# Convolution, normalised QKV, multi-head attention, projection and an MLP in fp32

A Trainium2 kernel in raw Bass, and a series of changes to it. Each change is traced through the code, then its result is given.

The kernel runs as stages, each a block in which every engine has its own instruction queue and all ordering between queues is by hand-written semaphore counts. Operands are split into a rounded high part and a low remainder, and the products are summed from both parts. The convolution walks 96 channel groups through three rotating slots and multiplies by banded tap matrices, while `SplitWeights` prepares a later stage's weights beside it. Attention walks 32 heads of 54 steps with two halves of `q`, `k_hi`, `k_lo` and `v`, and `products` trails `scores` by `LAG = 4` steps. The MLP walks six chunks per batch image, and each chunk's input is split into `x_hi` and `x_lo` ahead of its use.

## The inputs

The reference program's inputs, by name, type and shape:

~~~text
x: float32 [4, 384, 48, 48]
L0_conv_conv_w: float32 [384, 1, 7, 7]
L0_conv_bn_gamma: float32 [384]
L0_conv_bn_beta: float32 [384]
L0_conv_bn_mean: float32 [384]
L0_conv_bn_var: float32 [384]
L0_conv_ln_gamma: float32 [384]
L0_conv_ln_beta: float32 [384]
L0_conv_qkv_w: float32 [1152, 384]
L0_conv_qkv_b: float32 [1152]
L0_conv_proj_w: float32 [384, 384]
L0_conv_proj_b: float32 [384]
L1_conv_dw_w: float32 [384, 1, 7, 7]
L1_conv_dw_b: float32 [384]
L1_conv_ln_g: float32 [384]
L1_conv_ln_b: float32 [384]
L1_conv_w1: float32 [384, 1536]
L1_conv_b1: float32 [1536]
L1_conv_grn_g: float32 [1536]
L1_conv_grn_b: float32 [1536]
L1_conv_w2: float32 [1536, 384]
L1_conv_b2: float32 [384]
~~~

## The kernel

This version passes the check below. Parts that the changes do not touch are left out, as marked.

~~~python
from contextlib import ExitStack
from itertools import product
import numpy as np
import concourse.bass as bass
from concourse import mybir
from concourse.alu_op_type import AluOpType as ALU
F32 = mybir.dt.float32
F32R = mybir.dt.float32r
ACT = mybir.ActivationFunctionType
AX = mybir.AxisListType
B, C, H, W = 4, 384, 48, 48
N = H * W
P = 128
CT = C // P
HEADS, HD = 8, 48
CHUNK = 384
NCH = N // CHUNK
FH = 4 * C
FT = FH // P
PR, PW = 8, 4
PS = PR * PW
PC = P // PS
PG = C // PC
RB, WB = H // PR, W // PW
RUN = RB * WB
TALL = (RB + 1) * WB
TAPS = 6 * PS
KS = 7
LATE = KS // 2
HALF_S = PS // 2
HALF_N = HALF_S * RUN
EARLY_S = LATE * PW
PIECES_0, PIECES_1 = 2, 1
assert HALF_N == 3 * CHUNK and EARLY_S < HALF_S
def f32(ap):
    return ap.bitcast(F32)
def f32r(ap):
    return ap.bitcast(F32R)
def shared_consts(nc, ctx):
    ident = ctx.enter_context(nc.sbuf_tensor("ident", [P, P], F32))
    ones = ctx.enter_context(nc.sbuf_tensor("ones", [P, P], F32))
    made = ctx.enter_context(nc.semaphore("consts_made"))
    with nc.Block() as block:
        @block.gpsimd
        def _(pool):
            pool.memset(ident[:], 0.0).then_inc(made, 1)
            pool.memset(ones[:], 1.0).then_inc(made, 1)
            pool.wait_ge(made, 2)
            pool.affine_select(out=ident[:], in_=ident[:], compare_op=ALU.not_equal, fill=1.0, base=0,
                               pattern=[[-1, P]], channel_multiplier=1).then_inc(made, 1)
    return ident, ones
def half_pieces(n):
    return ((HALF_S, PS, WB),) if n % 2 else ((0, EARLY_S, 0), (EARLY_S, HALF_S, WB))
def at_least(eng, sem, count):
    if not isinstance(count, int) or count > 0:
        eng.wait_ge(sem, count)
class SplitWeights:
    PIECE = 1152
    def __init__(self, nc, held, staged, tag, *sources):
        self.sources = sources
        widths = [w.shape[1] for w in sources]
        self.hi = [held.enter_context(nc.sbuf_tensor(f"{tag}_hi{n}", [P, w], F32R)) for n, w in enumerate(widths)]
        self.lo = [held.enter_context(nc.sbuf_tensor(f"{tag}_lo{n}", [P, w], F32R)) for n, w in enumerate(widths)]
        self.raw = [staged.enter_context(nc.sbuf_tensor(f"{tag}_raw{n}", [P, w], F32)) for n, w in enumerate(widths)]
        self.arrived = held.enter_context(nc.semaphore(f"{tag}_arrived"))
        self.rounded = held.enter_context(nc.semaphore(f"{tag}_rounded"))
        self.ready = held.enter_context(nc.semaphore(f"{tag}_ready"))
        self.cuts = [(n, slice(at, at + self.PIECE)) for n, w in enumerate(widths) for at in range(0, w, self.PIECE)]
    def load(self, sp):
        for raw, src in zip(self.raw, self.sources):
            sp.dma_start(raw[:], src).then_inc(self.arrived, 16)
    def round(self, act, i):
        n, cut = self.cuts[i]
        if i == 0:
            act.wait_ge(self.arrived, 16 * len(self.sources))
        act.activation(self.hi[n][:, cut], self.raw[n][:, cut], ACT.Copy).then_inc(self.rounded, 1)
    def low(self, dve, i):
        n, cut = self.cuts[i]
        dve.wait_ge(self.rounded, i + 1)
        dve.tensor_tensor(self.lo[n][:, cut], self.raw[n][:, cut], f32(self.hi[n][:, cut]), ALU.subtract).then_inc(self.ready, 1)
def conv_stage(nc, tag, src, taps, affine, dst, beside, nb=B):
    BESIDE_AT = {8 * (i + 1): i for i in range(len(beside.cuts))}
    assert max(BESIDE_AT) < PG
    with ExitStack() as ctx:
        def sb(name, shape, dt=F32):
            return ctx.enter_context(nc.sbuf_tensor(f"{tag}_{name}", shape, dt))
        def psum(name, shape):
            return ctx.enter_context(nc.psum_tensor(f"{tag}_{name}", shape, F32))
        def sem(name):
            return ctx.enter_context(nc.semaphore(f"{tag}_{name}"))
# ... lines 91 to 114 left out
        steps_bn = 4 if batch_norm else 2
        def groups(eng, body):
            for g in range(PG):
                body(g, g % 3)
# ... lines 119 to 122 left out
        def uses(g, k):
            return (g - k) // 3
        block = ctx.enter_context(nc.Block())
        @block.sync
        def _(sp):
            def load(g):
                k, use = g % 3, g // 3
                at_least(sp, x_lo_made, g - 2)
                sp.dma_start(x_raw[:, k].rearrange("p b r w -> p b (r w)"), src_v[g]).then_inc(x_in[k], 16)
                at_least(sp, band_lo_made, g - 2)
                if g < 3:
                    sp.wait_ge(raw_zeroed, g + 1)
                for c in range(PC):
                    rows = slice(c * PS, (c + 1) * PS)
                    sp.dma_start(band_raw[rows, k, c].rearrange("p o s -> p (o s)"), taps[g, rows]).then_inc(tap_in[k], 16)
            load(0)
            sp.dma_start(par[:], affine).then_inc(par_in, 16)
            load(1)
            load(2)
            beside.load(sp)
            for g in range(3, PG):
                load(g)
            for k in range(3):
                sp.wait_ge(stored[k], PG // 3 * 16)
        @block.scalar
        def _(act):
            def band(g, k):
                act.wait_ge(tap_in[k], (uses(g, k) + 1) * PC * 16)
                at_least(act, conv_done, g - 2)
                act.activation(band_hi[:, k], band_raw[:, k].rearrange("p c o s -> p o c s"), ACT.Copy).then_inc(band_hi_made, 1)
            def finish(g, k):
                act.wait_ge(conv_done, g + 1)
                at_least(act, stored[k], uses(g, k) * 16)
# ... lines 156 to 161 left out
            def body(g, k):
                if within(g + 1):
                    band(g + 1, (k + 1) % 3)
                if not isinstance(g, int) or g >= 2:
                    store(g - 2, (k + 1) % 3)
                act.wait_ge(x_in[k], uses(g, k) * 16 + 16)
                at_least(act, conv_done, g - 2)
                act.activation(inner(x_hi, k), x_raw[:, k].rearrange("p b r w -> p w r b"), ACT.Copy).then_inc(x_hi_made, 1)
                if g >= 1:
                    finish(g - 1, (k + 2) % 3)
                if g in BESIDE_AT:
                    beside.round(act, BESIDE_AT[g])
# ... lines 174 to 184 left out
        def _(dve):
            def band(g, k):
                dve.wait_ge(band_hi_made, g + 1)
                at_least(dve, conv_done, g - 2)
                dve.tensor_tensor(band_lo[:, k], band_raw[:, k].rearrange("p c o s -> p o c s"), f32(band_hi[:, k]), ALU.subtract).then_inc(band_lo_made, 1)
            def body(g, k):
                at_least(dve, conv_done, g - 2)
                dve.wait_ge(x_hi_made, g + 1)
                dve.tensor_tensor(inner(x_lo, k), x_raw[:, k].rearrange("p b r w -> p w r b"), f32(inner(x_hi, k)),
                                  ALU.subtract).then_inc(x_lo_made, 1)
                if within(g + 1):
                    band(g + 1, (k + 1) % 3)
                if g - 1 in BESIDE_AT:
                    beside.low(dve, BESIDE_AT[g - 1])
            dve.memset(eps_bn[:], 1e-5)
            dve.memset(f32(x_hi[:]), 0.0).then_inc(zeroed, 1)
            dve.memset(f32(x_lo[:]), 0.0).then_inc(zeroed, 1)
            dve.wait_ge(par_in, 16)
            if batch_norm:
                dve.wait_ge(bn_sd, 1)
                dve.reciprocal(tmp[:, 1], tmp[:, 0]).then_inc(bn_dve, 1)
                dve.wait_ge(bn_dve, 1)
                dve.tensor_tensor(scale[:], par[:, 0], tmp[:, 1], ALU.mult).then_inc(bn_dve, 1)
                dve.wait_ge(bn_dve, 2)
                dve.tensor_tensor(tmp[:, 2], par[:, 2], scale[:], ALU.mult).then_inc(bn_dve, 1)
                dve.wait_ge(bn_dve, 3)
                dve.tensor_tensor(shift[:], par[:, 1], tmp[:, 2], ALU.subtract).then_inc(bn_dve, 1)
            else:
                dve.memset(scale[:], 1.0).then_inc(bn_dve, 1)
                dve.tensor_copy(shift[:], par[:, 0]).then_inc(bn_dve, 1)
            dve.wait_ge(zeroed, 2)
            band(0, 0)
            groups(dve, body)
        @block.gpsimd
        def _(pool):
            for k in range(3):
                pool.memset(band_raw[:, k], 0.0).then_inc(raw_zeroed, 1)
                pool.wait_ge(raw_zeroed, k + 1)
        @block.tensor
        def _(pe):
            def body(g, k):
                pe.wait_ge(band_hi_made, g + 1)
                pe.wait_ge(x_lo_made, g + 1)
                at_least(pe, res_made, g - 2)
                for j, (mat, x) in enumerate(((band_hi, x_hi), (band_hi, x_lo), (band_lo, x_hi))):
                    if j == 2:
                        pe.wait_ge(band_lo_made, g + 1)
                    for o in range(2):
                        for e in range(3):
                            last = pe.matmul(acc[:, k, 0:nb * (RB + 1) * WB],
                                             mat[:, k, (1 - o) * 3 + 2 - e].rearrange("p c s -> p (c s)"),
                                             x[:, k, e:e + WB, o:o + RB + 1, :].rearrange("p w r b -> p w (r b)"),
                                             start=j == 0 and o == 0 and e == 0, stop=j == 2 and o == 1 and e == 2)
                last.then_inc(conv_done, 1)
            groups(pe, body)
def qkv_stage(nc, ident, x, local, ln_g, ln_b, w, qb, kb, q_outs, k_outs, v_out, nb=B):
    S = nb * NCH
    NT = CHUNK // P
    OUTS = NT + 2 * CT
    with ExitStack() as ctx:
        def sb(name, shape, dt=F32):
            return ctx.enter_context(nc.sbuf_tensor(f"n_{name}", shape, dt))
        def psum(name, shape):
            return ctx.enter_context(nc.psum_tensor(f"n_{name}", shape, F32))
        def sem(name):
            return ctx.enter_context(nc.semaphore(f"n_{name}"))
# ... lines 251 to 286 left out
        L_PARTS = (PIECES_0 * CT * 16, PIECES_1 * CT * 16)
        block = ctx.enter_context(nc.Block())
        def chunks(eng, body):
            for it in range(NCH):
                body(it, it)
# ... lines 292 to 300 left out
        def _(sp):
# ... lines 302 to 311 left out
            local_half(0)
            sp.dma_start(gam[:], ln_g.rearrange("(t p) -> p t", p=P), allow_slow_non_contiguous=True).then_inc(par_in, 16)
            sp.dma_start(bet[:], ln_b.rearrange("(t p) -> p t", p=P), allow_slow_non_contiguous=True).then_inc(par_in, 16)
            for i, src in ((0, qb), (1, kb)):
                sp.dma_start(qk_bias[:, i], src.rearrange("(t p) -> p t", p=P), allow_slow_non_contiguous=True).then_inc(par_in, 16)
            for it in range(S + 3):
                if 1 <= it < S:
# ... lines 319 to 340 left out
        def _(dve):
# ... lines 342 to 352 left out
            def inverse(u):
                dve.wait_ge(sd_made, u + 1)
                dve.reciprocal(rstd[:], sd[:]).then_inc(rs_made, 1)
                at_least(dve, to_ch, (u - 3) * CT)
                dve.wait_ge(rs_made, u + 1)
            def normal(which, j, t):
                dve.tensor_scalar(nrm[:, which, j % 2, t], ps_tok[:, t, 0:C], mv[:, t, 0:1], rstd[:, t:t + 1],
                                  ALU.subtract, ALU.mult).then_inc(normed, 1)
            def v_low(s, j, t):
                if t == 0:
# ... lines 363 to 411 left out
        def _(act):
# ... lines 413 to 421 left out
            def v_high(s, j, t):
# ... lines 423 to 425 left out
                act.activation(f32r(v[:, j % 2, t, :, 0, :]), slot(j, t).rearrange("p (h d) -> p h d", d=HD),
                               ACT.Copy).then_inc(v_hi_made, 1)
            def k_high(s, j, t):
                if t == 0:
# ... lines 430 to 432 left out
            def high(n, m, t):
                act.wait_ge(full_made, n * CT + t + 1)
                act.activation(hi[:, m, t], full[:, m, t], ACT.Copy).then_inc(hi_made, 1)
            def body(it, j):
                s, n = it - 2, it - 1
# ... lines 438 to 468 left out
                if ends:
                    at_least(act, q_stored, (s - 1) * 32)
                    for t in range(CT):
                        act.wait_ge(out_taken, s * OUTS + NT + CT + t + 1)
                        act.activation(q_hi[:, k, t], q_full[:, k, t], ACT.Copy).then_inc(q_hi_made, 1)
            chunks(act, body)
        @block.gpsimd
        def _(pool):
            def body(it, j):
                s, n = it - 2, it - 1
                k, m = j % 2, (j + 1) % 2
                if earlier(it, 1):
                    at_least(pool, out_done, (n - 1) * OUTS)
                    for t in range(CT):
                        pool.wait_ge(hi_made, n * CT + t + 1)
                        pool.tensor_tensor(lo[:, m, t], full[:, m, t], f32(hi[:, m, t]), ALU.subtract).then_inc(lo_made, 1)
                if earlier(it, 2):
                    at_least(pool, q_stored, (s - 1) * 32)
                    for t in range(CT):
                        pool.wait_ge(q_hi_made, s * CT + t + 1)
                        pool.tensor_tensor(q_lo[:, k, t], q_full[:, k, t], f32(q_hi[:, k, t]), ALU.subtract).then_inc(q_lo_made, 1)
            chunks(pool, body)
        @block.tensor
        def _(pe):
            def tokens(u, src, first):
                at_least(pe, normed, u * NT)
                for t in range(NT):
# ... lines 496 to 523 left out
            def body(it, j):
                s, n = it - 2, it - 1
                if now(it):
                    pe.wait_ge(x_in, it * 16 + 16)
                    tokens(it * 2, xc[:, j % 2], 0)
                if earlier(it, 2):
                    if it == 2:
                        pe.wait_ge(w.ready, len(w.cuts))
                    pe.wait_ge(hi_made, s * CT + CT)
                    pe.wait_ge(lo_made, s * CT + CT)
                    outs(s, j, range(NT))
                if earlier(it, 1):
                    at_least(pe, l_full_made, n * CT)
                    channels(n * 2, 0, (j + 1) % 2)
                if now(it):
                    half = j // 3
                    pe.wait_ge(l_in[half], (it // NCH + 1) * L_PARTS[half])
                    tokens(it * 2 + 1, lc[:, half], j % 3 * CHUNK)
                if earlier(it, 2):
                    outs(s, j, range(NT, NT + CT))
                if earlier(it, 1):
                    pe.wait_ge(full_made, n * CT + CT)
                    channels(n * 2 + 1, 1, (j + 1) % 2)
                if earlier(it, 2):
                    outs(s, j, range(NT + CT, OUTS))
            chunks(pe, body)
def attend_stage(nc, ident, q_in, k_in, v_in, out, nb=B):
    NHEAD = nb * HEADS
    KT = N // P
    PAIRS = KT // 2
    STEPS = NCH * PAIRS
    LAG = 4
    SLOTS = 6
    QT = N // P
    HQ = QT // 2
    UNITS = QT * (NCH // 2)
    assert UNITS == STEPS and (2 * STEPS) % SLOTS == 0
    ROW = 2 * HD
    KB = 64
    MROW = KB + HD
    MAX_FROM = 12
    FOLD_0_AT = MAX_FROM + UNITS // 2 + 1
    FOLD_1_AT = MAX_FROM + 1
    TURN_LAG = 4
    MADE = 7
    AHEAD = STEPS - MAX_FROM
    HALF = STEPS // 2
    COMB_AT = {PAIRS * c + PAIRS - 1 + LAG + 2: c for c in range(NCH)}
    LO_DVE = [n for n in range(STEPS) if n % 2 == 1]
    ON_DVE = {n: i for i, n in enumerate(LO_DVE)}
    ON_POOL = {n: i for i, n in enumerate(n for n in range(STEPS) if n not in ON_DVE)}
    with ExitStack() as ctx:
        def sb(name, shape, dt=F32):
            return ctx.enter_context(nc.sbuf_tensor(f"a_{name}", shape, dt))
        def psum(name, shape):
            return ctx.enter_context(nc.psum_tensor(f"a_{name}", shape, F32))
        def sem(name):
            return ctx.enter_context(nc.semaphore(f"a_{name}"))
# ... lines 582 to 597 left out
        ps_m = psum("ps_m", [P, 2, 512])
        ps_x = psum("ps_x", [P, 512])
        q_k_hi_in, k_lo_in, v_in_sem = sem("q_k_hi_in"), sem("k_lo_in"), sem("v_arrived")
        made_pool, made_dve, made_k_lo = sem("made_pool"), sem("made_dve"), sem("made_k_lo")
        mx_done = [sem("mx_done_even"), sem("mx_done_odd")]
        mx_red = [sem("mx_red_even"), sem("mx_red_odd")]
        mx_fin = sem("mx_fin")
# ... lines 605 to 613 left out
        out_v = out.rearrange("b (c t p) (h d) -> b h c p t d", p=P, t=3, d=HD)
        def wait_lo(eng, h, n):
            if n in ON_POOL:
                at_least(eng, lo_pool, h * len(ON_POOL) + ON_POOL[n] + 1)
# ... lines 618 to 623 left out
        def bodies(body, eng):
            body(-1, 1, main=False, prev=False, nxt=True)
            body(0, 0, main=True, prev=False, nxt=True)
            for h in range(1, NHEAD - 1):
                body(h, h % 2, main=True, prev=True, nxt=True)
            body(NHEAD - 1, 1, main=True, prev=True, nxt=False)
            body(NHEAD, 0, main=False, prev=True, nxt=False)
        def max_bank(h, u):
            if isinstance(h, int) and h == 0 and u < AHEAD and u % 3:
                return ps_s[:, u % 3 - 1, :, 0:CHUNK]
            return ps_m[:, :, 0:CHUNK]
        def max_unit(h, par, n, main, nxt):
            if n >= MAX_FROM and nxt:
                return h + 1, 1 - par, n - MAX_FROM
            if n < MAX_FROM and main:
                return h, par, n + STEPS - MAX_FROM
            return None
        block = ctx.enter_context(nc.Block())
        @block.sync
        def _(sp):
            def load(g):
                b, h = g // HEADS, g % HEADS
                sp.wait_ge(q_k_hi_in, g * 64)
                at_least(sp, s_done, (g - 1) * STEPS)
                if g == 1:
                    sp.wait_ge(made_dve, MADE)
                for first_row, src in ((0, qh_v), (KB, ql_v)):
                    sp.dma_start(f32(k_hi[first_row:first_row + HD, g % 2]), kh_v[b, h]).then_inc(q_k_hi_in, 16)
                    sp.dma_start(f32(q[first_row:first_row + HD, g % 2]), src[b, h]).then_inc(q_k_hi_in, 16)
                sp.wait_ge(k_lo_in, g * 32)
                if g == 1:
                    sp.wait_ge(made_k_lo, 4)
                for first_row in (0, KB):
                    sp.dma_start(f32(k_lo[first_row:first_row + HD, g % 2]), kl_v[b, h]).then_inc(k_lo_in, 16)
                sp.wait_ge(v_in_sem, g * 16)
                at_least(sp, o_done, (g - 1) * STEPS)
                sp.dma_start(f32(v[:, g % 2, :, 0:ROW]), v_v[b, h]).then_inc(v_in_sem, 16)
            sp.wait_ge(made_dve, 4)
            sp.dma_start(f32(k_hi[0:HD, 0]), kh_v[0, 0]).then_inc(q_k_hi_in, 16)
            sp.dma_start(f32(q[0:HD, 0]), qh_v[0, 0]).then_inc(q_k_hi_in, 16)
            sp.wait_ge(made_k_lo, 2)
            sp.dma_start(f32(k_lo[0:HD, 0]), kl_v[0, 0]).then_inc(k_lo_in, 16)
            sp.dma_start(f32(v[:, 0, :, 0:ROW]), v_v[0, 0]).then_inc(v_in_sem, 16)
            def row(h, half):
                sp.wait_ge(row_out, h * 2 + half + 1)
# ... lines 669 to 685 left out
            store(NHEAD - 1, NCH - 1)
            sp.wait_ge(stored, NHEAD * NCH * 16)
        @block.gpsimd
        def _(pool):
            for g in range(2):
                pool.memset(f32(k_lo[32:64, g]), 0.0).then_inc(made_k_lo, 1)
                pool.memset(f32(k_lo[96:128, g]), 0.0).then_inc(made_k_lo, 1)
                pool.wait_ge(made_k_lo, g * 2 + 2)
            pool.memset(comb[:], 0.0).then_inc(made_pool, 1)
            pool.wait_ge(made_pool, 1)
            pool.affine_select(out=comb[:, 0:HD], in_=comb[:, 0:HD], compare_op=ALU.not_equal, fill=1.0, base=0,
                               pattern=[[-1, HD]], channel_multiplier=1).then_inc(made_pool, 1)
            pool.wait_ge(made_pool, 2)
            pool.affine_select(out=comb[:], in_=comb[:], compare_op=ALU.not_equal, fill=1.0, base=-HD,
                               pattern=[[-1, HD + 1]], channel_multiplier=1).then_inc(made_pool, 1)
            def body(h, par, main, prev, nxt):
                for n in range(STEPS):
                    if main and n in ON_POOL:
                        pool.wait_ge(e_hi_made, h * STEPS + n + 1)
                        at_least(pool, o_done, h * STEPS + n - SLOTS + 1)
                        e = slot(par, n)
                        pool.tensor_tensor(e_lo[:, e], e_full[:, e], f32(e_hi[:, e]), ALU.subtract).then_inc(lo_pool, 1)
            bodies(body, pool)
        @block.scalar
        def _(act):
            def hi_of(h, par, n):
                act.wait_ge(e_made, h * STEPS + n + 1)
                at_least(act, o_done, h * STEPS + n - SLOTS + 1)
                act.activation(e_hi[:, slot(par, n)], e_full[:, slot(par, n)], ACT.Copy).then_inc(e_hi_made, 1)
            def take_out(h, c):
                act.wait_ge(o_done, h * STEPS + PAIRS * (c + 1))
                at_least(act, comb_done, h * NCH + c - 1)
                act.activation(o_t[:, c % 2], ps_o[0:ROW + 1, 0:CHUNK], ACT.Copy).then_inc(o_out, 1)
            def row_of_maxima(h, par, half):
                act.wait_ge(row_turned, h * 2 + half + 1)
                at_least(act, row_in[half], h * 16)
                act.activation(f32r(mx_row[:, half]), ps_x[0:HQ, 0:P], ACT.Copy, scale=-1.0).then_inc(row_out, 1)
            act.wait_ge(made_dve, 4)
            act.dma_start(f32(k_hi[KB:KB + HD, 0]), kh_v[0, 0]).then_inc(q_k_hi_in, 16)
            act.dma_start(f32(q[KB:KB + HD, 0]), ql_v[0, 0]).then_inc(q_k_hi_in, 16)
            act.wait_ge(made_k_lo, 2)
            act.dma_start(f32(k_lo[KB:KB + HD, 0]), kl_v[0, 0]).then_inc(k_lo_in, 16)
            def body(h, par, main, prev, nxt):
                for n in range(STEPS):
                    c, r = divmod(n - LAG - 1, PAIRS)
                    if main and n >= LAG + PAIRS and r == PAIRS - 1:
                        take_out(h, c)
                    if prev and n == LAG:
                        take_out(h - 1, NCH - 1)
                    if main:
                        act.wait_ge(s_done, h * STEPS + n + 1)
                        p_h, p_n = back(h, n, SLOTS)
                        if prev or n >= SLOTS:
                            wait_lo(act, p_h, p_n)
                        act.activation(e_full[:, slot(par, n)], ps_s[:, n % 2, :, 0:CHUNK], ACT.Exp,
                                       scale=float(HD) ** -0.5).then_inc(e_made, 1)
                        if n >= 1:
                            hi_of(h, par, n - 1)
                    if n == 0 and prev:
                        hi_of(h - 1, 1 - par, STEPS - 1)
                    if nxt and n == FOLD_0_AT + TURN_LAG:
                        row_of_maxima(h + 1, 1 - par, 0)
                    if main and n == FOLD_1_AT + TURN_LAG:
                        row_of_maxima(h, par, 1)
            bodies(body, act)
        @block.vector
        def _(dve):
            dve.memset(f32(v[:, :, :, ROW:ROW + 1]), 1.0).then_inc(made_dve, 1)
            for g in range(2):
                dve.memset(f32(q[32:64, g]), 0.0).then_inc(made_dve, 1)
                dve.memset(f32(k_hi[32:64, g]), 1.0).then_inc(made_dve, 1)
                dve.memset(f32(k_hi[96:128, g]), 1.0).then_inc(made_dve, 1)
            def lo_of(h, par, n):
                dve.wait_ge(e_hi_made, h * STEPS + n + 1)
                at_least(dve, o_done, h * STEPS + n - SLOTS + 1)
                e = slot(par, n)
                dve.tensor_tensor(e_lo[:, e], e_full[:, e], f32(e_hi[:, e]), ALU.subtract).then_inc(lo_dve, 1)
            def maxima(h, par, u):
                t, pair = divmod(u, NCH // 2)
# ... lines 765 to 775 left out
            def normalise(h, c):
# ... lines 777 to 782 left out
                dve.tensor_tensor(o_tok[:, c % 2], sums[:, :, 0:HD],
                                  r_sum[:, c % 2, :].unsqueeze(2).to_broadcast([P, 3, HD]), ALU.mult).then_inc(o_made, 1)
            def body(h, par, main, prev, nxt):
                for n in range(STEPS):
                    unit = max_unit(h, par, n, main, nxt)
                    if unit is not None:
                        maxima(*unit)
                    if prev and n < 2 and n - 2 + STEPS in ON_DVE:
                        lo_of(h - 1, 1 - par, n - 2 + STEPS)
                    if main and n >= 2 and n - 2 in ON_DVE:
                        lo_of(h, par, n - 2)
                    if main and n in COMB_AT:
                        normalise(h, COMB_AT[n])
                    if prev and n + STEPS in COMB_AT:
                        normalise(h - 1, COMB_AT[n + STEPS])
                    if nxt and n == FOLD_0_AT:
                        fold(h + 1, 1 - par, 0)
                    if main and n == FOLD_1_AT:
                        fold(h, par, 1)
            bodies(body, dve)
        @block.tensor
        def _(pe):
            pe.wait_ge(made_pool, 3)
            pe.wait_ge(made_dve, MADE)
            pe.wait_ge(made_k_lo, 4)
            free = [None]
            def take_ps_x(sem_, count):
                if free[0] is not None:
                    at_least(pe, *free[0])
                free[0] = (sem_, count)
            def maxima(h, par, u):
                t, pair = divmod(u, NCH // 2)
                if u == 0:
                    pe.wait_ge(q_k_hi_in, (h + 1) * 64)
                held = u - 3 if isinstance(h, int) and h == 0 and u < AHEAD else u - 1
                at_least(pe, mx_red[held % 2], h * HALF + held // 2 + 1)
# ... lines 819 to 841 left out
            def products(h, par, n):
                c, r = divmod(n, PAIRS)
                if n == 0:
                    pe.wait_ge(v_in_sem, (h + 1) * 16)
                if r == 0:
                    at_least(pe, o_out, h * NCH + c)
                pe.wait_ge(e_hi_made, h * STEPS + n + 1)
                wait_lo(pe, h, n)
                for j, part in enumerate((e_hi, e_lo)):
                    for t in range(2):
                        last = pe.matmul(ps_o[0:ROW + 1, 0:CHUNK], v[:, par, 2 * r + t, 0:ROW + 1], part[:, slot(par, n), t],
                                         start=r == 0 and j == 0 and t == 0, stop=r == PAIRS - 1 and j == 1 and t == 1)
                last.then_inc(o_done, 1)
# ... lines 855 to 861 left out
            def turn(h, par, half):
                take_ps_x(row_out, h * 2 + half + 1)
                pe.wait_ge(mx_fin, h * 2 + half + 1)
                pe.transpose(ps_x[0:HQ, 0:P], mx[:, par, half * HQ:(half + 1) * HQ], ident[:]).then_inc(row_turned, 1)
            def body(h, par, main, prev, nxt):
                if prev:
                    free[0] = (o_made, (h - 1) * NCH + NCH - 1)
                for n in range(STEPS):
                    if main:
                        scores(h, par, n)
                    unit = max_unit(h, par, n, main, nxt)
                    if unit is not None:
                        maxima(*unit)
                    if main and n in COMB_AT:
                        combine(h, COMB_AT[n])
                    if prev and n + STEPS in COMB_AT:
                        combine(h - 1, COMB_AT[n + STEPS])
                    if nxt and n == FOLD_0_AT + TURN_LAG:
                        turn(h + 1, 1 - par, 0)
                    if main and n == FOLD_1_AT + TURN_LAG:
                        turn(h, par, 1)
                    if prev and n < LAG:
                        products(h - 1, 1 - par, n - LAG + STEPS)
                    if main and n >= LAG:
                        products(h, par, n - LAG)
            bodies(body, pe)
def project_stage(nc, ident, o, w, v_bias, p_bias, x, y, nb=B):
    S = nb * NCH
    T3 = CHUNK // P
    with ExitStack() as ctx:
        def sb(name, shape, dt=F32):
            return ctx.enter_context(nc.sbuf_tensor(f"p_{name}", shape, dt))
        def psum(name, shape):
            return ctx.enter_context(nc.psum_tensor(f"p_{name}", shape, F32))
        def sem(name):
            return ctx.enter_context(nc.semaphore(f"p_{name}"))
# ... lines 898 to 915 left out
        def _(sp):
            sp.dma_start(vb[:], v_bias.rearrange("(t p) -> p t", p=P), allow_slow_non_contiguous=True).then_inc(par_in, 16)
            sp.dma_start(pb[:], p_bias.rearrange("(t p) -> p t", p=P), allow_slow_non_contiguous=True).then_inc(par_in, 16)
            for it in range(S + 2):
                if it < S:
                    at_least(sp, o_in, it * 16)
                    at_least(sp, turned, (it - 1) * CT)
                    sp.dma_start(o_tok[:, it % 2], o_v[it]).then_inc(o_in, 16)
                    at_least(sp, res_in, it * 16)
                    at_least(sp, y_made, (it - 2) * CT)
                    sp.dma_start(res[:, it % 3], x_v[it // NCH, :, :, (it % NCH) * CHUNK:(it % NCH + 1) * CHUNK]).then_inc(res_in, 16)
                if it >= 2:
                    s = it - 2
                    at_least(sp, stored, s * 16)
                    sp.wait_ge(y_made, s * CT + CT)
                    sp.dma_start(y_v[s // NCH, :, :, (s % NCH) * CHUNK:(s % NCH + 1) * CHUNK], yt[:, s % 2]).then_inc(stored, 16)
            sp.wait_ge(stored, S * 16)
        @block.scalar
        def _(act):
            act.wait_ge(par_in, 32)
            for it in range(S):
                at_least(act, y_done, (it - 1) * CT)
                for t in range(CT):
                    act.wait_ge(turned, it * CT + t + 1)
                    act.activation(o_hi[:, it % 2, t], ps_t[:, t, 0:CHUNK], ACT.Identity,
                                   bias=vb[:, t:t + 1]).then_inc(hi_made, 1)
        @block.vector
        def _(dve):
            dve.wait_ge(par_in, 32)
            for it in range(S + 1):
                if it < S:
                    for t in range(CT):
                        dve.wait_ge(hi_made, it * CT + t + 1)
                        dve.scalar_tensor_tensor(out=o_lo[:, it % 2, t], in0=ps_t[:, t, 0:CHUNK], scalar=vb[:, t:t + 1],
                                                 in1=f32(o_hi[:, it % 2, t]), op0=ALU.add,
                                                 op1=ALU.subtract).then_inc(lo_made, 1)
                if it >= 1:
                    s = it - 1
                    at_least(dve, stored, (s - 1) * 16)
                    dve.wait_ge(res_in, (s + 1) * 16)
                    for t in range(CT):
                        dve.wait_ge(y_done, s * CT + t + 1)
                        dve.scalar_tensor_tensor(out=yt[:, s % 2, t], in0=ps_y[:, t, 0:CHUNK], scalar=pb[:, t:t + 1],
                                                 in1=res[:, s % 3, t], op0=ALU.add, op1=ALU.add).then_inc(y_made, 1)
        @block.tensor
        def _(pe):
            pe.wait_ge(w.ready, len(w.cuts))
            def turn(s, k):
                pe.wait_ge(o_in, (s + 1) * 16)
                at_least(pe, lo_made, s * CT)
                for c in range(CT):
                    for t in range(T3):
                        last = pe.transpose(ps_t[:, c, t * P:(t + 1) * P], o_tok[:, k, t, c * P:(c + 1) * P], ident[:])
                    last.then_inc(turned, 1)
            def mul(s, k):
                pe.wait_ge(lo_made, (s + 1) * CT)
                for m in range(CT):
                    at_least(pe, y_made, (s - 1) * CT + m + 1)
                    for j, (wp, op) in enumerate(((w_hi, o_hi), (w_hi, o_lo), (w_lo, o_hi))):
                        for c in range(CT):
                            last = pe.matmul(ps_y[:, m, 0:CHUNK], wp[:, c, m * P:(m + 1) * P], op[:, k, c],
                                             start=j == 0 and c == 0, stop=j == 2 and c == CT - 1)
                    last.then_inc(y_done, 1)
            turn(0, 0)
            for it in range(1, S):
                turn(it, it % 2)
                mul(it - 1, (it - 1) % 2)
            mul(S - 1, (S - 1) % 2)
def mlp_stage(nc, ident, ones, src, ln_g, ln_b, w, b1, grn_g, grn_b, b2, y, out, nb=B):
    with ExitStack() as ctx:
        def sb(name, shape, dt=F32):
            return ctx.enter_context(nc.sbuf_tensor(f"m_{name}", shape, dt))
        def psum(name, shape):
            return ctx.enter_context(nc.psum_tensor(f"m_{name}", shape, F32))
        def sem(name):
            return ctx.enter_context(nc.semaphore(f"m_{name}"))
        NF = NCH * FT
# ... lines 993 to 1006 left out
        NT = CHUNK // P
# ... lines 1008 to 1018 left out
        USES = FT - 1
        TOK_AT, SD_AT, NORMAL_AT = 2, 2, 3
        CH_AT = {7: 0, 8: 1, 9: 2}
        X_AT = {2: 0, 3: 1, 4: 2}
        NEXT_LN, NEXT_X = 3, 4
        NEXT_STATS, NEXT_SD, NEXT_NORMAL = {2: 0, 3: 1, 4: 2}, 5, {6: 0, 7: 1, 8: 2}
        NEXT_CH = {9: 0, 10: 1, 11: 2}
        def slot_used(eng, b, n):
            c, f = divmod(n - 2, FT)
            if n < 2:
                at_least(eng, y_done, b * NC3)
            elif f == FT - 1:
                eng.wait_ge(y_done, (b * NCH + c + 1) * CT)
            else:
                eng.wait_ge(h_used, (b * NCH + c) * USES + f + 1)
        GRN = 6
        def pieces(c):
# ... lines 1036 to 1048 left out
        PIECES = [len(pieces(c)) * CT * 16 for c in range(NCH)]
# ... lines 1050 to 1063 left out
        def _(sp):
            def raw(u):
                b, c = divmod(u, NCH)
                if c:
# ... lines 1068 to 1070 left out
                for at, s0, s1, n0, n1 in pieces(c):
                    for t in range(CT):
                        sp.dma_start(raw_of(u)[:, t, at:at + (s1 - s0) * (n1 - n0)].rearrange("p (s n) -> p s n", n=n1 - n0),
                                     src[t * P:(t + 1) * P, s0:s1, b, n0:n1]).then_inc(raw_in, 16)
            def results(b):
                for c in range(NCH):
# ... lines 1077 to 1088 left out
            for part, v in ((gam, ln_g), (bet, ln_b), (bias2, b2)):
                sp.dma_start(part[:], v.rearrange("(t p) -> p t", p=P), allow_slow_non_contiguous=True).then_inc(par_in, 16)
            for i, v in enumerate((b1, grn_g, grn_b)):
                sp.dma_start(par[:, i], v.rearrange("(t p) -> p t", p=P), allow_slow_non_contiguous=True).then_inc(par_in, 16)
            raw(1)
            for b in range(nb):
# ... lines 1095 to 1099 left out
        def _(act):
# ... lines 1101 to 1109 left out
            def x_high(u, t):
                act.wait_ge(full_made, u * 3 + t + 1)
                act.activation(x_hi[:, t], full[:, t], ACT.Copy).then_inc(x_hi_made, 1)
            def x_highs(u):
                at_least(act, x_free, u)
# ... lines 1115 to 1130 left out
            def down(b):
                act.wait_ge(tot_made, b + 1)
                act.activation(gx[:], tot[:], ACT.Sqrt).then_inc(gx_made, 1)
                for n in range(NF):
                    c, f = divmod(n, FT)
                    act.wait_ge(scaled, b * NF + n + 1)
                    slot_used(act, b, n)
                    act.activation(h_hi[:, n % 2], hid[:, f, c * CHUNK:(c + 1) * CHUNK], ACT.Copy).then_inc(h_hi_made, 1)
                    if b + 1 < nb and c == NEXT_LN and f == NEXT_SD:
                        deviation((b + 1) * NCH)
# ... lines 1141 to 1155 left out
        def _(dve):
# ... lines 1157 to 1168 left out
            def normal(u, t):
                dve.tensor_scalar(nrm_of(u)[:, t], tok_of(u)[:, t, 0:C], mv[:, t, 0:1], rstd[:, t:t + 1],
                                  ALU.subtract, ALU.mult).then_inc(normed, 1)
            def x_mid(u):
                at_least(dve, x_free, u)
                dve.wait_ge(full_made, u * 3 + 2)
                dve.tensor_copy(x_hi[:, 1], full[:, 1]).then_inc(x_mid_made, 1)
            def x_low(u, t):
                if t == 0:
                    at_least(dve, h_done, u * FT)
                if t == 1:
                    dve.wait_ge(x_mid_made, u + 1)
                else:
                    dve.wait_ge(x_hi_made, u * 2 + t // 2 + 1)
                dve.tensor_tensor(x_lo[:, t], full[:, t], f32(x_hi[:, t]), ALU.subtract).then_inc(x_lo_made, 1)
            def grn(b):
                dve.wait_ge(sq_made, (b + 1) * NF)
# ... lines 1186 to 1199 left out
            def up(b):
                for c in range(NCH):
                    u = b * NCH + c
                    for f in range(FT):
# ... lines 1204 to 1209 left out
                            inverse(u + 1)
                            for t in range(NT):
                                normal(u + 1, t)
                        if c + 1 < NCH and f == FT - 1:
                            x_mid(u + 1)
                        dve.wait_ge(h_made, b * NF + n + 1)
                        at_least(dve, sq_made, b * NF + n)
                        part = hid[:, f, c * CHUNK:(c + 1) * CHUNK]
                        if c + 1 < NCH and f == FT - 1:
                            for t in range(CT):
                                x_low(u + 1, t)
                        dve.tensor_tensor_reduce(junk[:], part, part, 1.0, 0.0, ALU.mult, ALU.add,
                                                 sq[:, f, c:c + 1]).then_inc(sq_made, 1)
            def sums(b, c):
# ... lines 1224 to 1232 left out
            def down(b):
# ... lines 1234 to 1236 left out
                for c in range(NCH):
                    ahead = (b + 1) * NCH if b + 1 < nb else None
                    for f in range(FT):
# ... lines 1240 to 1244 left out
                        dve.tensor_tensor(h_lo[:, n % 2], hid[:, f, c * CHUNK:(c + 1) * CHUNK], f32(h_hi[:, n % 2]),
                                          ALU.subtract).then_inc(h_lo_made, 1)
                        if f == 0 and c > 0:
                            sums(b, c - 1)
# ... lines 1249 to 1255 left out
                                    inverse(ahead)
                                normal(ahead, NEXT_NORMAL[f])
                        if ahead is not None and c == NEXT_X and f in X_AT:
                            if X_AT[f] == 0:
                                x_mid(ahead)
                            x_low(ahead, X_AT[f])
                sums(b, NCH - 1)
            dve.memset(eps[:], 1e-6).then_inc(eps_made, 1)
# ... lines 1264 to 1277 left out
        def _(pe):
# ... lines 1279 to 1335 left out
            for c in range(CT):
                channels(0, c)
            pe.wait_ge(w.ready, len(w.cuts))
            for b in range(nb):
                for c in range(NCH):
# ... lines 1341 to 1343 left out
                pe.wait_ge(full_made, (b + 1) * NC3)
                pe.matmul(ps_sum, ones[:], gx[:], start=True, stop=True).then_inc(gsum_done, 1)
                for c in range(NCH):
                    down(b, c)
def build(nc, a, out):
    def scratch(name, shape):
        return nc.dram_tensor(name, shape, F32, kind="Internal").ap()
# ... lines 1351 to 1368 left out
def kernel(**inputs):
# ... lines 1370 to 1406 left out
    aps = {k: nc.dram_tensor("in_" + k, v.shape, F32, kind="ExternalInput").ap() for k, v in arrays.items()}
    out = nc.dram_tensor("out", (B, C, N), F32, kind="ExternalOutput").ap()
# ... lines 1409 to 1412 left out
~~~

## The check

Each version is built for the chip and then run in the instruction-level simulator with its race detector on. The run must end, and the outputs must be finite and agree with the reference within bounds. A version can fail by a data race (a PSUM bank conflict among them), a semaphore race, a deadlock, NaN or inf, wrong values, a read of memory that it has not written, or a refusal by the build. The simulator fills memory that was never written with NaN and refuses most reads of bytes that still belong to an earlier tile.

## Change 1, to the kernel above

~~~diff
--- before.py
+++ after.py
@@ -149,7 +149,7 @@
             def band(g, k):
                 act.wait_ge(tap_in[k], (uses(g, k) + 1) * PC * 16)
                 at_least(act, conv_done, g - 2)
-                act.activation(band_hi[:, k], band_raw[:, k].rearrange("p c o s -> p o c s"), ACT.Copy).then_inc(band_hi_made, 1)
+                act.activation(band_hi[:, k], band_raw[:, k], ACT.Copy).then_inc(band_hi_made, 1)
             def finish(g, k):
                 act.wait_ge(conv_done, g + 1)
                 at_least(act, stored[k], uses(g, k) * 16)
@@ -186,7 +186,7 @@
             def band(g, k):
                 dve.wait_ge(band_hi_made, g + 1)
                 at_least(dve, conv_done, g - 2)
-                dve.tensor_tensor(band_lo[:, k], band_raw[:, k].rearrange("p c o s -> p o c s"), f32(band_hi[:, k]), ALU.subtract).then_inc(band_lo_made, 1)
+                dve.tensor_tensor(band_lo[:, k], band_raw[:, k], f32(band_hi[:, k]), ALU.subtract).then_inc(band_lo_made, 1)
             def body(g, k):
                 at_least(dve, conv_done, g - 2)
                 dve.wait_ge(x_hi_made, g + 1)
@@ -566,7 +566,9 @@
     FOLD_1_AT = MAX_FROM + 1
     TURN_LAG = 4
     MADE = 7
+    TURN = 10
     AHEAD = STEPS - MAX_FROM
+    assert (NHEAD - 2) % TURN == 0 and TURN % 2 == 0
     HALF = STEPS // 2
     COMB_AT = {PAIRS * c + PAIRS - 1 + LAG + 2: c for c in range(NCH)}
     LO_DVE = [n for n in range(STEPS) if n % 2 == 1]
~~~

The change drops the "p c o s -> p o c s" rearrangement from the reads of `band_raw` in both `band` functions of `conv_stage`, and adds an otherwise unused `TURN` with an assert to `attend_stage`. Two things are to be checked: whether `band_raw[:, k]` matches `band_hi[:, k]` and `band_lo[:, k]` in shape and axis order, and whether the assert on `NHEAD` and `TURN` holds for every build.

`load` writes taps through `band_raw[rows, k, c].rearrange("p o s -> p (o s)")`, so one slot of `band_raw` is [P, c = 4, o = 6, s = 32]. The tensor engine reads `mat[:, k, (1 - o) * 3 + 2 - e].rearrange("p c s -> p (c s)")`, so one slot of `band_hi` or `band_lo` is [P, o = 6, c = 4, s = 32]. Both hold 768 elements per partition. The Trainium skill ("DVE: scalar operands, raw-bit mode, write accounting and state across instructions") asks that the counts match, and they do, so elements pair by position.

Raw block (c, o) sits at position 6c + o and lands in matrix (6c + o) // 4, column block (6c + o) % 4. Partitions 0 to 31 hold taps only at c = 0. Their six blocks fill all four columns of matrix 0 and two of matrix 1, so channel 0's input feeds output channels 1, 2 and 3. `band_lo` uses the same pairing, so high plus low is this permuted matrix.

`NHEAD` is 4 * 8 = 32, 30 % 10 is 0 and 10 is even, so the assert holds. The convolution sums finite but wrong taps.

Verdict: it gives wrong values.

Result: the version gave wrong values.

~~~text
output 0 (4, 384, 48, 48): relative error 2.199e-01 (under 2e-2 is asked for); farthest at (3, 300, 3, 38): 1.9146591424942017 for 3.131551742553711
~~~

## Change 2, to the kernel above

~~~diff
--- before.py
+++ after.py
@@ -66,13 +66,13 @@
         self.rounded = held.enter_context(nc.semaphore(f"{tag}_rounded"))
         self.ready = held.enter_context(nc.semaphore(f"{tag}_ready"))
         self.cuts = [(n, slice(at, at + self.PIECE)) for n, w in enumerate(widths) for at in range(0, w, self.PIECE)]
-    def load(self, sp):
-        for raw, src in zip(self.raw, self.sources):
-            sp.dma_start(raw[:], src).then_inc(self.arrived, 16)
+    def load(self, sp, i):
+        n, cut = self.cuts[i]
+        at_least(sp, self.arrived, 16 * i)
+        sp.dma_start(self.raw[n][:, cut], self.sources[n][:, cut]).then_inc(self.arrived, 16)
     def round(self, act, i):
         n, cut = self.cuts[i]
-        if i == 0:
-            act.wait_ge(self.arrived, 16 * len(self.sources))
+        act.wait_ge(self.arrived, 16 * (i + 1))
         act.activation(self.hi[n][:, cut], self.raw[n][:, cut], ACT.Copy).then_inc(self.rounded, 1)
     def low(self, dve, i):
         n, cut = self.cuts[i]
@@ -80,6 +80,7 @@
         dve.tensor_tensor(self.lo[n][:, cut], self.raw[n][:, cut], f32(self.hi[n][:, cut]), ALU.subtract).then_inc(self.ready, 1)
 def conv_stage(nc, tag, src, taps, affine, dst, beside, nb=B):
     BESIDE_AT = {8 * (i + 1): i for i in range(len(beside.cuts))}
+    FETCH_AT = {g - 3: i for g, i in BESIDE_AT.items()}
     assert max(BESIDE_AT) < PG
     with ExitStack() as ctx:
         def sb(name, shape, dt=F32):
@@ -125,23 +126,26 @@
         block = ctx.enter_context(nc.Block())
         @block.sync
         def _(sp):
-            def load(g):
-                k, use = g % 3, g // 3
+            def load_x(g):
+                k = g % 3
                 at_least(sp, x_lo_made, g - 2)
                 sp.dma_start(x_raw[:, k].rearrange("p b r w -> p b (r w)"), src_v[g]).then_inc(x_in[k], 16)
+            def load_taps(g):
+                k = g % 3
                 at_least(sp, band_lo_made, g - 2)
                 if g < 3:
                     sp.wait_ge(raw_zeroed, g + 1)
                 for c in range(PC):
                     rows = slice(c * PS, (c + 1) * PS)
                     sp.dma_start(band_raw[rows, k, c].rearrange("p o s -> p (o s)"), taps[g, rows]).then_inc(tap_in[k], 16)
-            load(0)
+            load_x(0)
+            load_taps(0)
             sp.dma_start(par[:], affine).then_inc(par_in, 16)
-            load(1)
-            load(2)
-            beside.load(sp)
-            for g in range(3, PG):
-                load(g)
+            for g in range(1, PG):
+                load_taps(g)
+                load_x(g)
+                if g in FETCH_AT:
+                    beside.load(sp, FETCH_AT[g])
             for k in range(3):
                 sp.wait_ge(stored[k], PG // 3 * 16)
         @block.scalar
@@ -565,7 +569,7 @@
     FOLD_0_AT = MAX_FROM + UNITS // 2 + 1
     FOLD_1_AT = MAX_FROM + 1
     TURN_LAG = 4
-    MADE = 7
+    MADE = 5
     AHEAD = STEPS - MAX_FROM
     HALF = STEPS // 2
     COMB_AT = {PAIRS * c + PAIRS - 1 + LAG + 2: c for c in range(NCH)}
@@ -598,7 +602,7 @@
         ps_m = psum("ps_m", [P, 2, 512])
         ps_x = psum("ps_x", [P, 512])
         q_k_hi_in, k_lo_in, v_in_sem = sem("q_k_hi_in"), sem("k_lo_in"), sem("v_arrived")
-        made_pool, made_dve, made_k_lo = sem("made_pool"), sem("made_dve"), sem("made_k_lo")
+        made_pool, made_dve, made_k_lo, made_q = sem("made_pool"), sem("made_dve"), sem("made_k_lo"), sem("made_q")
         mx_done = [sem("mx_done_even"), sem("mx_done_odd")]
         mx_red = [sem("mx_red_even"), sem("mx_red_odd")]
         mx_fin = sem("mx_fin")
@@ -647,6 +651,7 @@
                 at_least(sp, s_done, (g - 1) * STEPS)
                 if g == 1:
                     sp.wait_ge(made_dve, MADE)
+                    sp.wait_ge(made_q, 2)
                 for first_row, src in ((0, qh_v), (KB, ql_v)):
                     sp.dma_start(f32(k_hi[first_row:first_row + HD, g % 2]), kh_v[b, h]).then_inc(q_k_hi_in, 16)
                     sp.dma_start(f32(q[first_row:first_row + HD, g % 2]), src[b, h]).then_inc(q_k_hi_in, 16)
@@ -658,10 +663,12 @@
                 sp.wait_ge(v_in_sem, g * 16)
                 at_least(sp, o_done, (g - 1) * STEPS)
                 sp.dma_start(f32(v[:, g % 2, :, 0:ROW]), v_v[b, h]).then_inc(v_in_sem, 16)
-            sp.wait_ge(made_dve, 4)
+            sp.wait_ge(made_dve, 2)
             sp.dma_start(f32(k_hi[0:HD, 0]), kh_v[0, 0]).then_inc(q_k_hi_in, 16)
+            sp.wait_ge(made_q, 1)
             sp.dma_start(f32(q[0:HD, 0]), qh_v[0, 0]).then_inc(q_k_hi_in, 16)
             sp.wait_ge(made_k_lo, 2)
+            sp.wait_ge(q_k_hi_in, 64)
             sp.dma_start(f32(k_lo[0:HD, 0]), kl_v[0, 0]).then_inc(k_lo_in, 16)
             sp.dma_start(f32(v[:, 0, :, 0:ROW]), v_v[0, 0]).then_inc(v_in_sem, 16)
             def row(h, half):
@@ -688,6 +695,7 @@
         @block.gpsimd
         def _(pool):
             for g in range(2):
+                pool.memset(f32(q[32:64, g]), 0.0).then_inc(made_q, 1)
                 pool.memset(f32(k_lo[32:64, g]), 0.0).then_inc(made_k_lo, 1)
                 pool.memset(f32(k_lo[96:128, g]), 0.0).then_inc(made_k_lo, 1)
                 pool.wait_ge(made_k_lo, g * 2 + 2)
@@ -720,10 +728,11 @@
                 act.wait_ge(row_turned, h * 2 + half + 1)
                 at_least(act, row_in[half], h * 16)
                 act.activation(f32r(mx_row[:, half]), ps_x[0:HQ, 0:P], ACT.Copy, scale=-1.0).then_inc(row_out, 1)
-            act.wait_ge(made_dve, 4)
+            act.wait_ge(made_dve, 2)
             act.dma_start(f32(k_hi[KB:KB + HD, 0]), kh_v[0, 0]).then_inc(q_k_hi_in, 16)
             act.dma_start(f32(q[KB:KB + HD, 0]), ql_v[0, 0]).then_inc(q_k_hi_in, 16)
             act.wait_ge(made_k_lo, 2)
+            act.wait_ge(q_k_hi_in, 64)
             act.dma_start(f32(k_lo[KB:KB + HD, 0]), kl_v[0, 0]).then_inc(k_lo_in, 16)
             def body(h, par, main, prev, nxt):
                 for n in range(STEPS):
@@ -750,11 +759,10 @@
             bodies(body, act)
         @block.vector
         def _(dve):
-            dve.memset(f32(v[:, :, :, ROW:ROW + 1]), 1.0).then_inc(made_dve, 1)
             for g in range(2):
-                dve.memset(f32(q[32:64, g]), 0.0).then_inc(made_dve, 1)
                 dve.memset(f32(k_hi[32:64, g]), 1.0).then_inc(made_dve, 1)
                 dve.memset(f32(k_hi[96:128, g]), 1.0).then_inc(made_dve, 1)
+            dve.memset(f32(v[:, :, :, ROW:ROW + 1]), 1.0).then_inc(made_dve, 1)
             def lo_of(h, par, n):
                 dve.wait_ge(e_hi_made, h * STEPS + n + 1)
                 at_least(dve, o_done, h * STEPS + n - SLOTS + 1)
@@ -803,7 +811,8 @@
         @block.tensor
         def _(pe):
             pe.wait_ge(made_pool, 3)
-            pe.wait_ge(made_dve, MADE)
+            pe.wait_ge(made_dve, 2)
+            pe.wait_ge(made_q, 1)
             pe.wait_ge(made_k_lo, 4)
             free = [None]
             def take_ps_x(sem_, count):
~~~

The change fetches `SplitWeights` piece by piece, reorders the conv loads, moves the `q` padding memsets to the pool queue under `made_q`, and lowers several opening waits of `attend_stage`. Two things are to be checked: whether each piece of `raw` has landed before `round` reads it, and whether every padding row of `q` and `k_hi` and the ones column of `v` is written before the tensor engine reads it.

`load(sp, i)` first waits for `arrived` at 16 * i, so one piece is in flight at a time. The Trainium skill ("DMA: Bandwidth & Descriptors") says the full 16 means all data landed, so the wait for 16 * (i + 1) in `round` covers pieces 0 to i. `FETCH_AT` issues piece i at g = 8i + 5, three groups before its `round`. The fetch waits only on earlier fetches, and `load_taps(g)` and `load_x(g)` still wait for group g - 3.

The tensor engine opens behind `made_dve` 2, `made_q` 1 and `made_k_lo` 4: the two half-0 `k_hi` memsets, half 0 of `q`, and all of `k_lo`. Half 1 is loaded behind `made_dve` 5 and `made_q` 2, and `maxima` of head 1 waits for `q_k_hi_in` at 128.

The ones column is the fifth vector memset. Before any `products`, `turn` for head 0 waits for `mx_fin` at 1. The scalar and pool blocks, printed whole, never raise it, unit steps exclude a DMA, and the tensor engine can write only PSUM, not the `mx` that `turn` reads next; the vector queue's fold does, behind the memset in a strict FIFO ("PSUM — Partial Sum Buffer" in the Trainium skill).

Verdict: it passes the check.

Result: the version passed the check.

## Change 3, to the kernel above

~~~diff
--- before.py
+++ after.py
@@ -566,7 +566,9 @@
     FOLD_1_AT = MAX_FROM + 1
     TURN_LAG = 4
     MADE = 7
+    TURN = 10
     AHEAD = STEPS - MAX_FROM
+    assert (NHEAD - 2) % TURN == 0 and TURN % 2 == 0
     HALF = STEPS // 2
     COMB_AT = {PAIRS * c + PAIRS - 1 + LAG + 2: c for c in range(NCH)}
     LO_DVE = [n for n in range(STEPS) if n % 2 == 1]
@@ -624,8 +626,9 @@
         def bodies(body, eng):
             body(-1, 1, main=False, prev=False, nxt=True)
             body(0, 0, main=True, prev=False, nxt=True)
-            for h in range(1, NHEAD - 1):
-                body(h, h % 2, main=True, prev=True, nxt=True)
+            with eng.Fori(0, (NHEAD - 2) // TURN) as i:
+                for j in range(1, TURN + 1):
+                    body(i * TURN + j, j % 2, main=True, prev=True, nxt=True)
             body(NHEAD - 1, 1, main=True, prev=True, nxt=False)
             body(NHEAD, 0, main=False, prev=True, nxt=False)
         def max_bank(h, u):
@@ -867,6 +870,10 @@
                 if prev:
                     free[0] = (o_made, (h - 1) * NCH + NCH - 1)
                 for n in range(STEPS):
+                    if prev and n < LAG:
+                        products(h - 1, 1 - par, n - LAG + STEPS)
+                    if main and n >= LAG:
+                        products(h, par, n - LAG)
                     if main:
                         scores(h, par, n)
                     unit = max_unit(h, par, n, main, nxt)
@@ -880,10 +887,6 @@
                         turn(h + 1, 1 - par, 0)
                     if main and n == FOLD_1_AT + TURN_LAG:
                         turn(h, par, 1)
-                    if prev and n < LAG:
-                        products(h - 1, 1 - par, n - LAG + STEPS)
-                    if main and n >= LAG:
-                        products(h, par, n - LAG)
             bodies(body, pe)
 def project_stage(nc, ident, o, w, v_bias, p_bias, x, y, nb=B):
     S = nb * NCH
@@ -1210,14 +1213,9 @@
                             inverse(u + 1)
                             for t in range(NT):
                                 normal(u + 1, t)
-                        if c + 1 < NCH and f == FT - 1:
-                            x_mid(u + 1)
                         dve.wait_ge(h_made, b * NF + n + 1)
                         at_least(dve, sq_made, b * NF + n)
                         part = hid[:, f, c * CHUNK:(c + 1) * CHUNK]
-                        if c + 1 < NCH and f == FT - 1:
-                            for t in range(CT):
-                                x_low(u + 1, t)
                         dve.tensor_tensor_reduce(junk[:], part, part, 1.0, 0.0, ALU.mult, ALU.add,
                                                  sq[:, f, c:c + 1]).then_inc(sq_made, 1)
             def sums(b, c):
@@ -1256,8 +1254,6 @@
                                     inverse(ahead)
                                 normal(ahead, NEXT_NORMAL[f])
                         if ahead is not None and c == NEXT_X and f in X_AT:
-                            if X_AT[f] == 0:
-                                x_mid(ahead)
                             x_low(ahead, X_AT[f])
                 sums(b, NCH - 1)
             dve.memset(eps[:], 1e-6).then_inc(eps_made, 1)
~~~

The change rolls the head loop of `bodies` into `Fori`, issues `products` ahead of `scores`, and removes the `x_mid` calls from `up` and `down` and the `x_low` calls from `up` in `mlp_stage`. Two things are to be checked: whether `products` waits only on work that needs no later `scores`, and whether `x_mid_made`, `x_lo_made` and their buffers still get every write their readers need.

At step n, `products(h, n - 4)` waits for `e_hi_made` at h * 54 + n - 3. The scalar queue raises it in its step n - 3, behind `s_done` for `scores(h, n - 3)`, which is already issued. At r == 0 it waits for `o_out`, and `take_out` stands before the scalar step's own `s_done` wait. No later `scores` is needed.

`x_mid(u)` is the writer of `x_hi[:, 1]` and raises `x_mid_made` to u + 1; `x_low(u, t)` writes `x_lo`. Chunk 1 got both in `up(0)` at c = 0, f = 11. With those calls gone, no printed call inside `up` or `down` raises `x_mid_made`, so the count of 2 for chunk 1 never comes.

The tensor engine reads chunk 1's operands behind those announcements, so it stops after the 12 tiles of chunk 0. At c = 1, f = 0 the vector queue needs the thirteenth tile, `hid[:, 0, 384:768]`, and waits for `h_made` at 13. That tile comes from chunk 1's products, and the vector queue is the only one that runs `x_mid`. No queue can end this wait. Even past it, `x_low(6, 1)` would wait on its own queue for `x_mid_made` at 7.

Verdict: it deadlocks.

Result: the version deadlocked.

~~~text
DeadlockException: Deadlock detected!
simulate(): machine quiescent with 51 timeline(s) still parked — deadlock:
  core 0 I-42195: parked on SemWait { wait: SyncWait { sync_type: semaphore, id: 209, ant_name: Some("m_to_tok"), wait_mode: sem_ge_imm, wait_value: Some(9), wait_reg: None }, receive_overhead_ns: 0 }
  core 0 I-42529: parked on SemWait { wait: SyncWait { sync_type: semaphore, id: 221, ant_name: Some("m_h_done"), wait_mode: sem_ge_imm, wait_value: Some(13), wait_reg: None }, receive_overhead_ns: 8 }
  core 0 I-42531: parked on DeviceAcquire { device: Engine { engine: Activation, component: WAIT_STAGE }, role: OTHER, parts: DeviceParts { mask: 65535, mode: 0 } }
  core 0 I-42533: parked on DeviceAcquire { device: Engine { engine: Activation, component: WAIT_STAGE }, role: OTHER, parts: DeviceParts { mask: 65535, mode: 0 } }
[cut]
~~~

## Change 4, on top of change 2

~~~diff
--- before.py
+++ after.py
@@ -694,11 +694,13 @@
             sp.wait_ge(stored, NHEAD * NCH * 16)
         @block.gpsimd
         def _(pool):
-            for g in range(2):
+            def pad(g):
                 pool.memset(f32(q[32:64, g]), 0.0).then_inc(made_q, 1)
                 pool.memset(f32(k_lo[32:64, g]), 0.0).then_inc(made_k_lo, 1)
                 pool.memset(f32(k_lo[96:128, g]), 0.0).then_inc(made_k_lo, 1)
+                pool.wait_ge(made_q, g + 1)
                 pool.wait_ge(made_k_lo, g * 2 + 2)
+            pad(0)
             pool.memset(comb[:], 0.0).then_inc(made_pool, 1)
             pool.wait_ge(made_pool, 1)
             pool.affine_select(out=comb[:, 0:HD], in_=comb[:, 0:HD], compare_op=ALU.not_equal, fill=1.0, base=0,
@@ -706,6 +708,8 @@
             pool.wait_ge(made_pool, 2)
             pool.affine_select(out=comb[:], in_=comb[:], compare_op=ALU.not_equal, fill=1.0, base=-HD,
                                pattern=[[-1, HD + 1]], channel_multiplier=1).then_inc(made_pool, 1)
+            pool.wait_ge(made_pool, 3)
+            pad(1)
             def body(h, par, main, prev, nxt):
                 for n in range(STEPS):
                     if main and n in ON_POOL:
@@ -813,7 +817,7 @@
             pe.wait_ge(made_pool, 3)
             pe.wait_ge(made_dve, 2)
             pe.wait_ge(made_q, 1)
-            pe.wait_ge(made_k_lo, 4)
+            pe.wait_ge(made_k_lo, 2)
             free = [None]
             def take_ps_x(sem_, count):
                 if free[0] is not None:
@@ -851,6 +855,7 @@
             def products(h, par, n):
                 c, r = divmod(n, PAIRS)
                 if n == 0:
+                    pe.wait_ge(made_dve, MADE)
                     pe.wait_ge(v_in_sem, (h + 1) * 16)
                 if r == 0:
                     at_least(pe, o_out, h * NCH + c)
~~~

The change splits the pool padding into `pad(0)` before `comb` and `pad(1)` after it, lowers the tensor engine's opening `made_k_lo` wait to 2, and makes `products` wait for `made_dve`. Two things are to be checked: whether every access to half 1 of `q` and `k_lo` is ordered after `pad(1)`, and whether the ones column of `v` is complete before `products` first reads it.

`pad(1)` raises `made_q` to 2 and `made_k_lo` to 4, and the pool queue waits for both counts before its `body` work begins. `load(1)` issues DMAs into half 1 of `q` only after `made_q` 2, and into half 1 of `k_lo` only after `made_k_lo` 4. On the tensor queue, `products(0, 0)` runs at step 4 of `body(0, ...)`. Step 0 is in `ON_POOL`, so it waits for `lo_pool` at 1, which the pool raises only after `pad(1)` has completed.

Head 1's first `maxima` comes at step 12 of that body, and its `scores` come in the next body. Every half-1 read on the tensor queue therefore follows `pad(1)`. Half 0 needs `made_q` 1 and `made_k_lo` 2, and both come from `pad(0)`, whose closing waits hold back everything after it.

The vector queue raises `made_dve` by four `k_hi` memsets and fifth by the memset of `v[:, :, :, ROW:ROW + 1]`, which covers both halves. `MADE` is 5, and `products` waits for it at n == 0, before its first matmul. The five memsets wait on nothing, so the new wait closes no circle.

Verdict: it passes the check.

Result: the version passed the check.

## Change 5, to the kernel above

~~~diff
--- before.py
+++ after.py
@@ -566,7 +566,9 @@
     FOLD_1_AT = MAX_FROM + 1
     TURN_LAG = 4
     MADE = 7
+    TURN = 10
     AHEAD = STEPS - MAX_FROM
+    assert (NHEAD - 2) % TURN == 0 and TURN % 2 == 0
     HALF = STEPS // 2
     COMB_AT = {PAIRS * c + PAIRS - 1 + LAG + 2: c for c in range(NCH)}
     LO_DVE = [n for n in range(STEPS) if n % 2 == 1]
@@ -624,8 +626,9 @@
         def bodies(body, eng):
             body(-1, 1, main=False, prev=False, nxt=True)
             body(0, 0, main=True, prev=False, nxt=True)
-            for h in range(1, NHEAD - 1):
-                body(h, h % 2, main=True, prev=True, nxt=True)
+            with eng.Fori(0, (NHEAD - 2) // TURN) as i:
+                for j in range(1, TURN + 1):
+                    body(i * TURN + j, j % 2, main=True, prev=True, nxt=True)
             body(NHEAD - 1, 1, main=True, prev=True, nxt=False)
             body(NHEAD, 0, main=False, prev=True, nxt=False)
         def max_bank(h, u):
@@ -867,6 +870,10 @@
                 if prev:
                     free[0] = (o_made, (h - 1) * NCH + NCH - 1)
                 for n in range(STEPS):
+                    if prev and n < LAG:
+                        products(h - 1, 1 - par, n - LAG + STEPS)
+                    if main and n >= LAG:
+                        products(h, par, n - LAG)
                     if main:
                         scores(h, par, n)
                     unit = max_unit(h, par, n, main, nxt)
@@ -880,10 +887,6 @@
                         turn(h + 1, 1 - par, 0)
                     if main and n == FOLD_1_AT + TURN_LAG:
                         turn(h, par, 1)
-                    if prev and n < LAG:
-                        products(h - 1, 1 - par, n - LAG + STEPS)
-                    if main and n >= LAG:
-                        products(h, par, n - LAG)
             bodies(body, pe)
 def project_stage(nc, ident, o, w, v_bias, p_bias, x, y, nb=B):
     S = nb * NCH
~~~

The change rolls the head loop of `bodies` into a `Fori` of `TURN` heads per pass and moves `products` ahead of `scores` in the tensor engine's body. Two things are to be checked: whether `products` waits only on work that needs no `scores` or `maxima` issued after it, and whether buffer parity and semaphore counts stay right when `h` is the expression `i * TURN + j`.

At step n the tensor queue has issued `scores` and `maxima` through n - 1. `products(h, n - 4)` needs `hi_of(h, n - 4)` from scalar step n - 3, which waits for `scores(h, n - 3)`. Its low part comes from the pool behind that, or from vector step n - 2 behind the `maxima` of that step. At n = 9c + 4 it needs `o_out`; `take_out` precedes that scalar step's `s_done` wait, so `scores` through n - 1 suffice. For n = 3, step 53 of the previous head needs scalar step 0 and vector step 1 of this one, both fed already. No wait points forward.

`NHEAD` is 32, so `Fori` makes 3 passes of j = 1 to 10, and h covers 1 to 30. `TURN` is even, so j % 2 equals h % 2. Counts such as `h * STEPS + n + 1` are expressions, and `at_least` always waits on a non-integer count; for h of 1 or more those counts hold. The `isinstance` tests for head 0 see integers, since bodies -1 and 0 stay outside. `free[0]` is set anew at each body with `prev`, so no traced state leaks between passes.

Verdict: it passes the check.

Result: the version passed the check.

## Change 6, on top of change 4

~~~diff
--- before.py
+++ after.py
@@ -708,8 +708,6 @@
             pool.wait_ge(made_pool, 2)
             pool.affine_select(out=comb[:], in_=comb[:], compare_op=ALU.not_equal, fill=1.0, base=-HD,
                                pattern=[[-1, HD + 1]], channel_multiplier=1).then_inc(made_pool, 1)
-            pool.wait_ge(made_pool, 3)
-            pad(1)
             def body(h, par, main, prev, nxt):
                 for n in range(STEPS):
                     if main and n in ON_POOL:
~~~

The change removes the pool queue's wait for `made_pool` to reach 3 and the call `pad(1)` that followed it. Two things are to be checked: whether `made_q` and `made_k_lo` reach the counts that `load(1)` on the sync queue waits for, and whether the padding rows of half 1 of `q` and `k_lo` are written before the tensor engine reads them.

`pad(0)` runs one memset that raises `made_q` and two that raise `made_k_lo`, so after the removal the totals are 1 and 2. `load(1)` on the sync queue passes `q_k_hi_in` at 64 and `made_dve` at 5, then meets `sp.wait_ge(made_q, 2)`. Nothing left in the program adds to `made_q`, so the sync queue stops before it issues head 1's four DMAs of `q` and `k_hi`, and `q_k_hi_in` stays at 64. The wait for `made_k_lo` at 4 further down could not be met either.

Half 1's padding rows are indeed never written, but the tensor engine does not get there. In `body(0, ...)` at step 12 it issues `scores(0, 0, 12)`, then `maxima` of head 1 with u == 0, which waits for `q_k_hi_in` at 128. It stands there with `products` issued through step 7, so `o_done` is 8.

The scalar queue at step 13 calls `take_out(0, 0)`, which needs `o_done` at 9. `e_hi_made` therefore stays at 12, and the pool queue, at n = 12, waits for 13. Every queue now rests on the sync queue's unmet `made_q`, a deadlock.

Verdict: it deadlocks.

Result: the version deadlocked.

~~~text
DeadlockException: Deadlock detected!
simulate(): machine quiescent with 8 timeline(s) still parked — deadlock:
  Core 0: SP is stuck at I-11082 (DMACopy, kernel.py:656): a_made_q (Sem154) is 1 and must be >= 2. Everything found on this core that adds to it has run; PL I-12156 (Memset, kernel.py:698) is the last in program order.
  Core 0: PE is stuck at I-33657 (EventSemaphore, just before kernel.py:833): a_q_k_hi_in (Sem148) is 64 and must be >= 128. SP I-11082 (DMACopy, kernel.py:656) would add 16, but SP is stuck at it; 123 more instructions would add to it.
  Core 0: DVE is stuck at I-26018 (TensorReduce, kernel.py:778): a_mx_done_even (Sem155) is 27 and must be >= 28. PE I-33659 (Matmult, kernel.py:833) would add 1, but comes 2 instructions after I-33657, where PE is stuck; 836 more instructions would add to it.
[cut]
~~~

## Change 7, on top of change 4

~~~diff
--- before.py
+++ after.py
@@ -698,9 +698,7 @@
                 pool.memset(f32(q[32:64, g]), 0.0).then_inc(made_q, 1)
                 pool.memset(f32(k_lo[32:64, g]), 0.0).then_inc(made_k_lo, 1)
                 pool.memset(f32(k_lo[96:128, g]), 0.0).then_inc(made_k_lo, 1)
-                pool.wait_ge(made_q, g + 1)
                 pool.wait_ge(made_k_lo, g * 2 + 2)
-            pad(0)
             pool.memset(comb[:], 0.0).then_inc(made_pool, 1)
             pool.wait_ge(made_pool, 1)
             pool.affine_select(out=comb[:, 0:HD], in_=comb[:, 0:HD], compare_op=ALU.not_equal, fill=1.0, base=0,
~~~

The change removes the call `pad(0)` from the pool queue and the `made_q` wait from `pad`, leaving `pad(1)` after `comb`. Two things are to be checked: whether `made_k_lo` and `made_q` reach every count that the pool, sync, scalar and tensor queues wait for, and whether the padding rows of half 0 of `q` and `k_lo` are written before the tensor engine reads them.

Only `pad(1)` is left. Its memsets bring `made_q` to 1 and `made_k_lo` to 2, and all three write half 1. These counts are what the opening waits ask for: sync needs `made_q` 1 and `made_k_lo` 2, scalar needs `made_k_lo` 2, and the tensor engine needs `made_pool` 3, `made_dve` 2, `made_q` 1 and `made_k_lo` 2. All of them open on the wrong half. The pool's own `pool.wait_ge(made_k_lo, g * 2 + 2)` asks for 4 and never passes, and `load(1)` would wait for `made_q` at 2 forever.

Half 0 of `q` gets rows 0 to 47 and 64 to 111 from the opening DMAs. Rows 48 to 63, which `pad(0)` zeroed, have no writer and still hold bytes of an earlier stage. `q_k_hi_in` reaches 64, so `maxima` of head 0 with u == 0, in `body(-1, ...)`, proceeds and reads those rows of `q`.

The stuck pool queue would starve `products(0, 0)` of `lo_pool`, but that comes one body later, so the bad read is met first. A chip would be harmed too: `pad(0)` also zeroed the padding rows of half 0 of `k_lo`, so stale values there enter every score of head 0.

Verdict: it reads memory that it has not written, or goes out of bounds.

Result: the version read memory that it had not written, or went out of bounds.

~~~text
RuntimeError: Attempt to read data for sbuf tensor a_q (id: 51) accessed memory that's potentially conflicting with
  - n_xc (line 250, 
~~~
